# A change to a kernel

A Trainium2 kernel in raw Bass. Each change is traced through the code before it is run; then its result is given, and at the end why.

## The inputs

From the reference program:

~~~python
kernel_name = 'mk_gps_d1_gnn_r8_762b44'
~~~

The reference program's inputs, by name, type and shape:

~~~text
x: float32 [6250, 256]
src: int32 [100000]
dst: int32 [100000]
L0_gnn_fc1_w: float32 [256, 256]
L0_gnn_attn_l1: float32 [8, 32]
L0_gnn_attn_r1: float32 [8, 32]
L0_gnn_bias1: float32 [256]
L0_gnn_fc2_w: float32 [256, 256]
L0_gnn_attn_l2: float32 [1, 256]
L0_gnn_attn_r2: float32 [1, 256]
L0_gnn_bias2: float32 [256]
L0_gnn_wb0: float32 [256, 256]
L0_gnn_bb0: float32 [256]
L0_gnn_wb1: float32 [256, 512]
L0_gnn_bb1: float32 [256]
L0_mix_w_qkv: float32 [256, 768]
L0_mix_b_qkv: float32 [768]
L0_mix_norm_g: float32 [256]
L0_mix_norm_b: float32 [256]
L0_mix_w_fc1: float32 [256, 768]
L0_mix_b_fc1: float32 [768]
L0_mix_w_fc2: float32 [768, 256]
L0_mix_b_fc2: float32 [256]
L0_ffn_gate_w: float32 [256, 8]
L0_ffn_gate_b: float32 [8]
L0_ffn_w1: float32 [8, 256, 1024]
L0_ffn_b1: float32 [8, 1024]
L0_ffn_w2: float32 [8, 1024, 256]
L0_ffn_b2: float32 [8, 256]
~~~

## The kernel

This version passes the check below. Parts that the changes do not touch are left out, as marked.

~~~python
from contextlib import ExitStack
import concourse.bass as bass
from concourse import mybir
F32 = mybir.dt.float32
I32 = mybir.dt.int32
U32 = mybir.dt.uint32
BF16 = mybir.dt.bfloat16
ALU = mybir.AluOpType
ACT = mybir.ActivationFunctionType
AX = mybir.AxisListType.X
P = 128
N, D = 6250, 256
NODES_T = 125
NT = N // NODES_T
E = 100000
ET = -(-E // P)
ROWS = 112
RT = 7
ET_PAD = ROWS * RT
GROUP = 16
BATCHES = 52
# ... lines 22 to 24 left out
STEPS = (BATCHES + 2) * GROUP
# ... lines 26 to 28 left out
H1, D1 = 8, 32
# ... lines 30 to 42 left out
class Chain:
    def __init__(self, eng, sem, turn=0, per_turn=0, base=0):
        self.eng, self.sem, self.turn, self.per_turn, self.base, self.n = eng, sem, turn, per_turn, base, 0
    def done(self, ins):
        ins.then_inc(self.sem, 1)
        self.n += 1
        return self.n
    def wait(self, n=None):
        n = self.n if n is None else n
        self.eng.wait_ge(self.sem, self.turn * self.per_turn + (self.base + n))
    def wait_apart(self, hold):
        self.wait()
        self.eng.sem_inc(hold, 1)
    def close(self):
        assert self.n == self.per_turn, (self.n, self.per_turn)
        return self.base + self.n
def sb(nc, scope, name, shape, dt=F32):
    return scope.enter_context(nc.sbuf_tensor(name, list(shape), dt))
def ps(nc, scope, name, shape=(P, 512), dt=F32):
# ... lines 62 to 69 left out
def place(u, i, ring, n, ahead=0):
    return (u + ahead) % n, i * (ring // n) + (u + ahead) // n
EVEN = 112
LANDED = 32
def spread_rows(queue, to, frm, landed):
    queue.dma_start(to[0:EVEN], frm[0:EVEN]).then_inc(landed, 16)
    queue.dma_start(to[EVEN:NODES_T], frm[EVEN:NODES_T]).then_inc(landed, 16)
def of_pair(dram, p):
    return dram[bass.ds(p * 2 * NODES_T, 2 * NODES_T), :].rearrange("(k p) d -> p k d", p=NODES_T)
def walk(eng, body, ring, stops=(), between=()):
    pairs = NT // 2
    lo = 0
    for n, stop in enumerate(stops):
        with eng.Fori(lo, stop) as i:
            for u in range(ring):
                body(i * ring + u, u, i, pairs // 2)
        lo = stop
        if n < len(between) and between[n]:
            between[n](eng)
    for p in range(lo * ring, pairs):
        body(p, p % ring, p // ring, p)
class StepTables:
    def __init__(self, nc, m, scope, banks):
# ... lines 93 to 97 left out
        self.fin_b = t("fin_b", [P, ET_PAD])
        self.step_no, self.edge_t, self.node_t, self.base = [t(n, [P, RT]) for n in ("step_no", "edge_t", "node_t", "base")]
# ... lines 100 to 105 stand in the diff
        self.copied_out, self.table = s("edges_converted"), s("edge_table_stored")
        self.fin_ready, self.fin_moved, self.tiles_known = s("fin_ready"), s("fin_moved"), s("tiles_known")
        self.gathered, self.flags_made, self.stored = s("rows_of_steps_gathered"), s("flags_made"), s("step_tables_stored")
        self.turned, self.copied, self.own = s("steps_turned"), s("steps_copied"), s("steps_dve")
        self.loads = 2 * RT + 3
    def pool_start(self, pool):
# ... lines 112 to 114 left out
        pool.memset(m.ones[:, :], 1.0).then_inc(consts, 1)
        pool.memset(m.ident[:, :], 0.0).then_inc(consts, 1)
        pool.wait_ge(consts, 2)
        pool.affine_select(out=m.ident[:, :], in_=m.ident[:, :], compare_op=ALU.not_equal, fill=1.0,
                           base=0, pattern=[[-1, P]], channel_multiplier=1).then_inc(consts, 1)
        for to, pattern, base, by_lane in ((m.lane, [[0, 1]], 0, 1), (m.iota, [[1, NODES_T]], 0, 0),
                                           (self.bounds, [[NODES_T, NT - 1]], NODES_T, 0),
                                           (self.tile_no, [[ROWS, RT]], 0, 1), (self.step_no, [[P, RT]], 0, 1)):
            pool.iota(to[:, :], pattern=pattern, base=base, channel_multiplier=by_lane,
                      allow_small_or_imprecise_dtypes=True).then_inc(consts, 1)
    def pool_gather(self, pool):
# ... lines 126 to 132 left out
    def sync_load(self, sp):
# ... lines 134 to 145 left out
        row = E // P - (RT - 1) * ROWS
        sp.dma_start(ei[0:1, 0, P + 1:ROW_E], m.dst[0:WIN - 1].rearrange("(a b) -> a b", a=1)).then_inc(loaded, 16)
        sp.dma_start(ei[row:row + 1, RT - 1, 0:rest], m.src[E - rest:E].rearrange("(a b) -> a b", a=1)).then_inc(loaded, 16)
# ... lines 149 to 159 left out
    def sync_stores(self, sp):
        m, stored = self.m, self.stored
        sp.wait_ge(self.tiles_known, 1)
        sp.dma_start(m.step_node.rearrange("(c p) -> p c", p=P), self.node_i[:, :]).then_inc(stored, 16)
        sp.wait_ge(self.flags_made, 1)
        sp.dma_start(m.step_cont.rearrange("(c p) -> p c", p=P), self.cont[:, :]).then_inc(stored, 16)
        sp.dma_start(m.step_link.rearrange("(c p) s -> p c s", p=P), self.link[:, :, :]).then_inc(stored, 16)
        whole = STEPS // P
# ... lines 168 to 184 stand in the diff
        me.done(dve.tensor_copy(self.ef[:, :, :], self.ei[:, :, :]))
        me.wait()
# ... lines 187 to 197 left out
        me = self.me
# ... lines 199 to 212 left out
    def vector_flags(self, dve):
        me = self.me
        rows, dl, flag, link, inside, cont = self.rows, self.dl, self.flag, self.link, self.inside, self.cont
        dve.wait_ge(self.gathered, 16 * RT)
# ... lines 217 to 242 left out
    def tensor_turn(self, pe):
        pe.wait_ge(self.gathered, 16 * RT)
        pe.wait_ge(self.flags_made, 1)
        for q in range(2 * RT):
# ... lines 247 to 250 left out
            pe.transpose(self.tp[q % 4][:, 0:w], (self.rows[0:w, c, 0:P], self.dl[0:w, c, :])[q % 2],
                         self.m.ident[0:w, 0:w]).then_inc(self.turned, 1)
class WeightFold:
    def __init__(self, nc, m, scope, banks, pair):
# ... lines 255 to 258 left out
        s = m.sem
        self.loaded, self.iota_done, self.turned = s("weights_loaded"), s("weights_iota"), s("weights_turned")
        self.copied, self.own, self.folded, self.ready = s("weights_copied"), s("weights_dve"), s("weights_folded"), s("weights_ready")
# ... lines 262 to 268 left out
            for c in range(4):
                self.blocks.append((raw[:, r, 3 * D + c * P:3 * D + c * P + P], m.wb1T[:, c, r * P:r * P + P]))
# ... lines 271 to 277 stand in the diff
                 for k, name in enumerate(["L0_gnn_fc1_w", "L0_gnn_wb0", "L0_gnn_fc2_w"])]
        pairs += [(raw[:, :, 3 * D:5 * D], io["L0_gnn_wb1"].rearrange("(r p) c -> p r c", p=P)),
                  (self.wqkv[:, :, :], io["L0_mix_w_qkv"].rearrange("(r p) c -> p r c", p=P))]
        pairs += [(self.att[:, :, k], io[name].rearrange("h d -> (h d)").rearrange("(r p) -> p r", p=P))
                  for k, name in enumerate(["L0_gnn_attn_l1", "L0_gnn_attn_r1", "L0_gnn_attn_l2", "L0_gnn_attn_r2"])]
        pairs += [(to, io[name].rearrange("(a b) -> a b", a=1).to_broadcast([P, w]))
# ... lines 284 to 290 stand in the diff
        for to, frm in pairs:
            queue.dma_start(to, frm).then_inc(self.loaded, 16)
    def pool_start(self, pool):
        m, done = self.m, self.iota_done
# ... lines 295 to 298 left out
    def tensor(self, pe):
        raw, tp, fp = self.raw, self.tp, self.fp
        pe.wait_ge(self.loaded, 16 * self.loads)
        for q, (frm, _to) in enumerate(self.blocks):
            if q >= 4:
                pe.wait_ge(self.copied, q - 3)
            pe.transpose(tp[q % 4][:, 0:P], frm, self.m.ident[:, :]).then_inc(self.turned, 1)
# ... lines 306 to 312 left out
    def vector(self, dve):
        m, mask, head_of, spread, fp = self.m, self.mask, self.head_of, self.spread, self.fp
        me = Chain(dve, self.own)
        dve.wait_ge(self.loaded, 16 * self.loads)
# ... lines 317 to 329 left out
        for q, (_frm, to) in enumerate(self.blocks):
# ... lines 331 to 340 left out
def prepare(nc, m):
    W = 2 * NODES_T
    PAIRS = NT // 2
    with ExitStack() as scope:
# ... lines 345 to 349 left out
        xn = sb(nc, scope, "xn", [NODES_T, 2, 2, D + 1])
# ... lines 351 to 354 left out
        pG = [ps(nc, scope, f"pG{k}") for k in range(2)]
        banks = [pA[0][0], pA[0][1], pA[1][0], pA[1][1]]
        steps = StepTables(nc, m, scope, banks)
        fold = WeightFold(nc, m, scope, banks, pT)
        s = m.sem
        x_in = [s(f"x_loaded{u}") for u in range(4)]
        x_used, var_ready, rstd_ready, xn_ready, xn_used = s("x_used"), s("var_ready"), s("rstd_ready"), s("xn_ready"), s("xn_used")
        xT_done, xT_ready, proj_done, psum_used = s("xT_done"), s("xT_ready"), s("proj_done"), s("proj_psum_used")
        sent = [s(f"proj_sent{u}") for u in range(2)]
        xn_sent = [s(f"xn_sent{u}") for u in range(2)]
        xT_sent = [s(f"xT_sent{u}") for u in range(2)]
        own, own_act, base_ready, summed = s("proj_dve"), s("proj_act"), s("proj_base"), s("gram_copied")
        with nc.Block() as block:
            @block.sync
            def _(sp):
                def load(p, u):
                    spread_rows(sp, xt[:, u], of_pair(m.x, p), x_in[u])
                def turn(p, u, i, at):
# ... lines 373 to 375 left out
                    sp.wait_ge(xn_ready, p + 1)
                    spread_rows(sp, of_pair(m.xn_d, p), xn[:, u % 2, :, 0:D], xn_sent[u % 2])
# ... lines 378 to 388 stand in the diff
                    for done, each in ((sent[u], LANDED), (xn_sent[u], LANDED), (xT_sent[u], 16)):
                        sp.wait_ge(done, each * n + each)
            @block.gpsimd
            def _(pool):
                steps.pool_start(pool)
                fold.pool_start(pool)
                pool.memset(xn[:, :, :, D:D + 1], 1.0).then_inc(base_ready, 1)
                pool.memset(stage[:, :, :, 0:H1 * (D1 + 1)], 1.0).then_inc(base_ready, 1)
                pool.wait_ge(fold.iota_done, 2)
                def turn(p, u, i, at):
                    pool.wait_ge(var_ready, p + 1)
                    pool.tensor_tensor(rstd[:, u, :], var[:, u, :], m.half[0:NODES_T, :].to_broadcast([NODES_T, 2]), ALU.pow
# ... lines 401 to 407 stand in the diff
                    for done, each in ((sent[u], LANDED), (xn_sent[u], LANDED), (xT_sent[u], 16)):
                        dve.sem_inc(done, each)
                dve.sem_inc(x_used, 1)
                dve.sem_inc(xn_used, 2)
                def moments(me, p, u, fill, v):
                    dve.wait_ge(x_in[u], LANDED * fill + LANDED)
                    for k in range(2):
                        me.done(dve.bn_stats(stats[:, k, :], xt[:, u, k, :]))
                    me.wait_apart(m.hold)
# ... lines 417 to 420 left out
                def turn(p, u, i, at):
# ... lines 422 to 428 left out
                    dve.wait_ge(xn_sent[v], LANDED * place(u, i, 4, 2)[1] + LANDED)
# ... lines 430 to 440 left out
                dve.wait_ge(base_ready, 2)
                walk(nc.vector, turn, 4, (1, 2, 6), (steps.vector_steps, steps.vector_flags))
# ... lines 443 to 449 stand in the diff
                fold.tensor(pe)
# ... lines 451 to 454 left out
                def turn_and_sum(p, u):
                    pe.wait_ge(xn_ready, p + 1)
                    for k in range(2):
                        for c in range(2):
                            ins = pe.transpose(pT[u][:, k * W + c * NODES_T:k * W + (c + 1) * NODES_T],
                                               xn[:, u, k, c * P:c * P + P], m.ident[0:NODES_T, 0:NODES_T])
# ... lines 461 to 467 stand in the diff
                    if more:
                        turn_and_sum(p + 1, 1 - u)
                    pe.wait_ge(xT_ready, p + 1)
                    pe.wait_ge(psum_used, p + 1)
# ... lines 472 to 475 left out
                    ins.then_inc(proj_done, 1)
                turn_and_sum(0, 0)
                over_pairs(nc.tensor, turn)
                pe.wait_ge(psum_used, PAIRS + 2)
                steps.tensor_turn(pe)
            @block.scalar
            def _(act):
                fold.load(act)
                def take_turned(p, u, fill):
                    act.wait_ge(xT_done, p + 1)
                    act.wait_ge(xT_sent[u], 16 * fill + 16)
                    act.copy(xT[:, u].rearrange("p k n -> p (k n)"), pT[u][:, 0:2 * W]).then_inc(xT_ready, 1)
                def turn(p, u, i, more):
# ... lines 489 to 491 left out
                    act.wait_ge(proj_done, p + 1)
                    act.wait_ge(sent[u], LANDED * i + LANDED)
                    for k in range(2):
                        got = pA[u][k][0:NODES_T, :]
# ... lines 496 to 500 left out
                    act.sem_inc(psum_used, 1)
# ... lines 502 to 534 left out
class SkipBeside(Beside):
    FIRST = BATCHES - 8
# ... lines 537 to 540 left out
        self.pZ = ps(nc, scope, "skip_pZ")
# ... lines 542 to 546 left out
        self.inn, self.sent = [s(f"skip_xT_in{u}") for u in range(2)], s("skip_sent")
        self.done, self.ready, self.zeroed = s("skip_done"), s("skip_ready"), s("expert_rows_zeroed")
        self.loaded, self.mul, self.took, self.own = s("mix_loaded"), s("mix_mul"), s("mix_took"), s("mix_dve")
        self.mx_ready, self.exp_done = s("mix_mx"), s("mix_exp")
    def load(self, sp, t, u):
        sp.dma_start(self.xT[:, u, :], self.m.xT_d[bass.ds(t * P, P), :]).then_inc(self.inn[u], 16)
# ... lines 553 to 555 left out
    def sync_start(self, sp):
        m, loaded = self.m, self.loaded
        flat = lambda name: m.io[name].rearrange("(r p) -> p r", p=P)
        sp.dma_start(m.wf1[:, :, :], m.io["L0_mix_w_fc1"].rearrange("(r p) c -> p r c", p=P)).then_inc(loaded, 16)
        sp.dma_start(m.wf2[:, :, :], m.io["L0_mix_w_fc2"].rearrange("(r p) c -> p r c", p=P)).then_inc(loaded, 16)
# ... lines 561 to 563 left out
        sp.dma_start(self.bqT[:, :], m.io["L0_mix_b_qkv"][0:D].rearrange("(r p) -> p r", p=P)).then_inc(loaded, 16)
# ... lines 565 to 575 left out
    def sync_end(self, sp):
        sp.wait_ge(self.loaded, 96)
        sp.wait_ge(self.sent, LANDED * NT + LANDED)
        sp.wait_ge(self.zeroed, 16 * NT)
    def attend(self, pe, at):
        m, to, n = self.m, self.pZ, at - self.FIRST
        G, Wk, Wv = m.gram, m.wkv[:, :, 0:D], m.wkv[:, :, D:2 * D]
# ... lines 583 to 585 left out
        if n:
# ... lines 587 to 593 stand in the diff
                    pe.matmul(to[:, c * D:c * D + D], G[:, r, c * P:c * P + P], Wv[:, r, :], start=(r == 0), stop=False)
                ins = pe.matmul(to[:, c * D:c * D + D], self.srow[:, c * P:c * P + P], bv, start=False, stop=True)
# ... lines 596 to 622 left out
    def vector_start(self, dve):
        self.me = Chain(dve, self.own)
        dve.sem_inc(self.sent, LANDED)
    def vector_end(self, dve, j, at):
        n, m, me, got = at - self.FIRST, self.m, self.me, self.pZ
# ... lines 628 to 630 left out
        if n == 4:
# ... lines 632 to 634 left out
            for c in range(2):
                for h in range(2):
                    lo = 64 * h
                    me.done(dve.tensor_scalar(BD[lo:lo + 64, c, lo:lo + 64], L[lo:lo + 64, c, :], sm[lo:lo + 64, c:c + 1],
                                              None, ALU.mult))
# ... lines 640 to 645 stand in the diff
        if n == 2:
# ... lines 647 to 675 left out
    def tensor(self, pe, b, j, at, k):
# ... lines 677 to 681 left out
        to = self.pZ[0:NODES_T, part * D:part * D + D]
        if k == 2:
            pe.wait_ge(self.inn[at % 2], j * 16 + 16)
# ... lines 685 to 694 left out
    def scalar_late(self, act, b, j, at):
        if at < NT:
            act.wait_ge(self.done, b + 1)
            act.wait_ge(self.sent, b * LANDED + LANDED)
            act.copy(self.out[:, :], self.pZ[0:NODES_T, :]).then_inc(self.ready, 1)
class MixerBeside(Beside):
    PAIRS = NT // 2
    def __init__(self, nc, m, scope):
        W = 2 * NODES_T
        t = lambda n, shape: sb(nc, scope, "mix_" + n, shape)
# ... lines 705 to 711 stand in the diff
        s = m.sem
        self.inn, self.used, self.sent = s("mix_in"), s("mix_in_used"), s("mix_sent")
        self.rows_spread, self.xf_done = s("mix_rows_spread"), s("xf_done")
# ... lines 715 to 721 stand in the diff
        sp.dma_start(self.xT[:, :, :].rearrange("p k w -> p (k w)").rearrange("p (k w) -> p k w", k=2),
                     m.xT_d[bass.ds(p * 2 * P, 2 * P), :].rearrange("(k p) d -> p k d", p=P)).then_inc(self.inn, 16)
# ... lines 724 to 728 left out
    def sync(self, sp, b, j, at):
# ... lines 730 to 735 stand in the diff
    def sync_end(self, sp):
        sp.wait_ge(self.sent, LANDED * self.PAIRS)
    def gpsimd(self, pool, p):
        pool.wait_ge(self.var_ready, p + 1)
        pool.sem_inc(self.m.hold, 1)
        pool.tensor_tensor(self.rstd[:, :], self.var[:, :], self.m.half[0:NODES_T, :].to_broadcast([NODES_T, 2]), ALU.pow
                           ).then_inc(self.rstd_ready, 1)
    def center(self, dve, p):
        r, flat = self.r, lambda a: a.rearrange("p k d -> p (k d)")
        me = Chain(dve, self.own, p, 6)
        dve.wait_ge(self.xf_done, p + 1)
# ... lines 747 to 753 stand in the diff
        me.wait_apart(self.m.hold)
# ... lines 755 to 757 left out
        me.close()
# ... lines 759 to 765 stand in the diff
        if at % 2 == 0 and at // 2 < self.PAIRS:
            dve.wait_ge(self.rstd_ready, j + 1)
            for k in range(2):
                dve.tensor_scalar(self.hn[:, k, :], self.r[:, k, :], self.mv[:, k, 0:1], self.rstd[:, k:k + 1],
                                  ALU.subtract, ALU.mult).then_inc(self.hn_ready, 1)
    def vector_end(self, dve, j, at):
        if at % 2 == 0 and 1 <= at // 2 <= self.PAIRS:
            dve.wait_ge(self.fc2_done, j)
            dve.wait_ge(self.kept, j + 1)
# ... lines 775 to 784 stand in the diff
    def attend(self, pe, p, k, c):
        ins = pe.matmul(self.pX[0:NODES_T, k * D:k * D + D], self.xT[:, k, c * NODES_T:(c + 1) * NODES_T],
                        self.m.wx[:, c, :], start=(c == 0), stop=(c == 1))
# ... lines 788 to 797 stand in the diff
                self.attend(pe, 0, k, c)
    def tensor(self, pe, b, j, at, k):
        W = 2 * NODES_T
        pairs = self.PAIRS
        if at % 2 == 0:
# ... lines 803 to 820 left out
            if at // 2 + 1 < pairs and k >= 12:
                if k == 12:
                    pe.wait_ge(self.inn, j * (LANDED + 16) + 2 * (LANDED + 16))
                    pe.wait_ge(self.hT_ready, j + 1)
                self.attend(pe, j + 1, (k - 12) // 2, k % 2)
        elif at // 2 < pairs and 1 <= k <= 6:
            q = k - 1
            if q == 0:
                pe.wait_ge(self.hT_ready, j + 1)
                if at // 2 >= 1:
                    pe.wait_ge(self.out_ready, j)
# ... lines 832 to 845 left out
def convolve(nc, m, name, heads, width, table, er, acc, degree, with_mixer):
    H, C = heads, width + 1
# ... lines 848 to 851 left out
    with ExitStack() as scope:
        def t(n, shape, dt=F32):
            return sb(nc, scope, f"{name}_{n}", shape, dt)
# ... lines 855 to 874 left out
        met = t("met", [H, 2, 2 * GROUP + 2])
# ... lines 876 to 878 left out
        scale = t("scale", [NODES_T, H])
# ... lines 880 to 896 left out
        agg_done, add_done, own, parts_ready = s("agg_done"), s("add_done"), s("own"), s("parts_ready")
# ... lines 898 to 900 left out
        FIRST, TAIL = 2, 6
# ... lines 902 to 912 left out
        with nc.Block() as block:
            @block.sync
            def _(sp):
# ... lines 916 to 919 left out
                def load_flags(n, u):
                    frm = m.step_flag[bass.ds(n * GROUP, GROUP), 0:H, :].rearrange("s h e -> (s h) e") if H == H1 else \
# ... lines 922 to 982 left out
            def _(act):
# ... lines 984 to 989 left out
                def one_hot_nodes(me, par, fill):
                    def near():
                        act.wait_ge(loaded[par], fill * 16 + 16)
                        me.done(act.activation(dl_b[:, par, :], dl_b[:, par, :], ACT.Abs, bias=m.lane[:, :],
                                               scale=-1.0))
# ... lines 995 to 1000 left out
                def one_hot_edges(me, n, q):
# ... lines 1002 to 1004 left out
                    for k in range(q * CHUNK, (q + 1) * CHUNK):
                        me.done(act.activation(hot[:, k, :], m.iota[:, :], ACT.Abs,
                                               bias=m.dl_all[:, bass.ds(n * GROUP + k, 1)], scale=-1.0))
# ... lines 1008 to 1061 left out
            def _(dve):
# ... lines 1063 to 1170 left out
                def turn(b, u, i, at):
# ... lines 1172 to 1178 left out
                    fill = after(u, i, 1, 6, 2)[1]
# ... lines 1180 to 1192 left out
                    scaled = me.done(dve.tensor_tensor(part, part, scale[:, :].rearrange("p (h a) -> p h a", a=1)
# ... lines 1194 to 1312 left out
def finish_first(nc, m):
    W = 2 * NODES_T
    PAIRS = NT // 2
    with ExitStack() as scope:
        z = sb(nc, scope, "z", [NODES_T, 4, 2, 2, D])
        inv = sb(nc, scope, "inv", [NODES_T, NT, H1])
# ... lines 1319 to 1367 stand in the diff
                start.done(dve.tensor_scalar(m.norm[:, :], acc[:, :, H1 * C1], 1.0, None, ALU.max))
                start.wait()
# ... lines 1370 to 1375 stand in the diff
                        me.done(dve.scalar_tensor_tensor(z[:, q, k, 0, :], z[:, q, k, 0, :], m.norm[:, bass.ds(p * 2 + k, 1)],
                                                         m.bias_b[0:NODES_T, 0, :], ALU.mult, ALU.add))
# ... lines 1378 to 1382 left out
                            ALU.mult))
                    me.wait()
# ... lines 1385 to 1401 stand in the diff
                walk(nc.vector, turn, 4, (5,))
            @block.tensor
            def _(pe):
# ... lines 1405 to 1411 left out
                def turn(p, u, i, at):
                    v = u % 2
                    if at + 1 < PAIRS:
# ... lines 1415 to 1421 stand in the diff
                            pe.matmul(pA[v][k][0:NODES_T, 0:D + 2], lhs(c), m.w2e[:, c, :], start=(c == 0), stop=(c == 1))
                        for c in range(2):
                            ins = pe.matmul(pZ[v][0:NODES_T, k * D:k * D + D], lhs(c), m.wb1T[:, 2 + c, :],
                                            start=(c == 0), stop=(c == 1))
                    ins.then_inc(proj_done, 1)
                turn_h(0, 0)
                walk(nc.tensor, turn, 4, (5,))
# ... lines 1429 to 1434 stand in the diff
                def turn(p, u, i, at):
                    me = Chain(act, own_act, p, 6)
# ... lines 1437 to 1442 stand in the diff
                        me.done(act.copy(stage[:, v, k, 0:D], pA[v][k][0:NODES_T, 0:D]))
# ... lines 1444 to 1447 left out
                    act.sem_inc(psum_used, 1)
# ... lines 1449 to 1460 stand in the diff
        xn_all = sb(nc, scope, "xn_all", [NODES_T, NT, D])
# ... lines 1462 to 1472 left out
        before = sb(nc, scope, "before", [NODES_T, NT, EXPERTS])
# ... lines 1474 to 1476 left out
        kept = sb(nc, scope, "kept", [NODES_T, NT])
# ... lines 1478 to 1483 left out
        s = m.sem
        inn = [s(f"route_in{u}") for u in range(4)]
        used, var_ready, rstd_ready, xn_ready = s("route_used"), s("route_var"), s("route_rstd"), s("route_xn")
        xT_done, xT_ready, gate_done, own = s("route_xT_done"), s("route_xT_ready"), s("gate_done"), s("route_dve")
# ... lines 1488 to 1492 left out
        with nc.Block() as block:
            @block.sync
# ... lines 1495 to 1502 stand in the diff
                def turn(p, u, i, more):
# ... lines 1504 to 1517 left out
            def _(dve):
# ... lines 1519 to 1522 left out
                start.wait()
# ... lines 1524 to 1541 stand in the diff
                        me.done(dve.bn_stats(stats[:, k, :], m.acc[:, bass.ds(p * 2 + k, 1), 0:D].rearrange("p a d -> p (a d)")))
                    me.wait_apart(m.hold)
# ... lines 1544 to 1547 left out
                def normalise(me, p, v):
                    dve.wait_ge(rstd_ready, p + 1)
                    dve.wait_ge(xn_used, p + 1)
                    for k in range(2):
                        me.done(dve.tensor_scalar(xn[:, v, k, :], m.acc[:, bass.ds(p * 2 + k, 1), 0:D].rearrange("p a d -> p (a d)"),
                                                  mv[:, v, k, 0:1], rstd[:, v, k:k + 1], ALU.subtract, ALU.mult))
# ... lines 1554 to 1560 stand in the diff
                    me.close()
# ... lines 1562 to 1685 left out
def experts(nc, m):
    HT = 4
    W = HT * NODES_T
    FQ = FF // P
    with ExitStack() as scope:
        xr = sb(nc, scope, "xr", [NODES_T, 2, HT, D])
# ... lines 1692 to 1699 left out
        pF = [ps(nc, scope, f"eF{k}") for k in range(4)]
# ... lines 1701 to 1703 left out
        x_in = [s(f"expert_x{u}") for u in range(2)]
# ... lines 1705 to 1708 left out
        sent = [s(f"expert_sent{u}") for u in range(2)]
# ... lines 1710 to 1795 left out
def combine(nc, m, out):
    K = 5
    with ExitStack() as scope:
        at = sb(nc, scope, "read_now", [NODES_T, 2, K], I32)
# ... lines 1800 to 1804 left out
        moved, scaled, done, own, zero_made = s("read_moved"), s("y_scaled"), s("combined"), s("combine_dve"), s("zero_made")
        y_in = [s(f"y_in{u}") for u in range(2)]
        sent = [s(f"out_sent{u}") for u in range(2)]
# ... lines 1808 to 1811 left out
        with nc.Block() as block:
# ... lines 1813 to 1844 left out
            def _(dve):
# ... lines 1846 to 1848 left out
                def turn(n, u, i):
# ... lines 1850 to 1858 left out
                    me.wait_apart(m.hold)
                    me.done(dve.copy_predicated(y, mask[:, :, :], clipped[:, :, :]))
                    me.wait()
                    dve.tensor_tensor(y, y, m.acc[:, bass.ds(n * K, K), 0:D], ALU.add).then_inc(done, 1)
# ... lines 1863 to 1866 left out
def gps_layer(nc, io, out):
    with ExitStack() as ctx:
        def dram(name, shape, dt=F32):
            return nc.dram_tensor(name, shape, dt, kind="Internal").ap()
# ... lines 1871 to 1880 left out
        m.sem = new_sem
        m.io = io
# ... lines 1883 to 1888 left out
        m.step_flag = dram("step_flag", [STEPS, H1, P + 1])
        m.step_link = dram("step_link", [RT * P, 2])
        m.step_node = dram("step_node", [RT * P], I32)
# ... lines 1892 to 1898 stand in the diff
        m.ybuf = dram("ybuf", [EXPERTS * SLOTS, D])
        t = lambda name, shape, dt=F32: sb(nc, ctx, name, shape, dt)
        m.ident, m.ones, m.lane, m.iota = t("ident", [P, P]), t("ones", [P, P]), t("lane", [P, 1]), t("iota", [P, NODES_T])
# ... lines 1902 to 1904 left out
        m.norm = t("norm", [NODES_T, NT])
        m.wb0T, m.wb1T, m.w2e = t("wb0T", [P, 2, D]), t("wb1T", [P, 4, D]), t("w2e", [P, 2, D + 2])
        m.er1, m.er2 = t("er1", [NODES_T, NT, H1]), t("er2", [NODES_T, NT, 1])
        m.brow, m.bias_b = t("brow", [1, 6, D]), t("bias_b", [P, 2, D])
# ... lines 1909 to 1911 left out
        m.hold = once("hold")
        ctx.enter_context(nc.allow_non_contiguous_dma(reason="small vectors, laid out by partition once"))
        m.acc = t("acc", [NODES_T, NT, H1 * C1 + 1])
# ... lines 1915 to 1934 left out
def kernel(**inputs):
# ... lines 1936 to 1940 left out
    arrays, io = {}, {}
    for name in _INS:
        a = _np.ascontiguousarray(inputs[name])
        arrays[f"in_{name}_dram"] = a
        io[name] = nc.dram_tensor(f"in_{name}_dram", a.shape, _mybir.dt.from_np(a.dtype), kind="ExternalInput").ap()
# ... lines 1946 to 1949 left out
~~~

## The check

Each version is built for the chip and then run in the instruction-level simulator with its race detector on. The run must end, and the outputs must be finite and agree with the reference within bounds. A version can fail by a data race, a semaphore race, a deadlock, NaN or inf, wrong values, a read of memory that it has not written, or a refusal by the build. The simulator fills memory that was never written with NaN and refuses most reads of bytes that still belong to an earlier tile.

## Change 1, to the kernel above

~~~diff
--- before.py
+++ after.py
@@ -100,6 +100,7 @@
         self.edge_i, self.node_i = t("edge_i", [P, RT], I32), t("node_i", [P, RT], I32)
         self.rows, self.dl, self.dl16 = t("rows", [P, RT, ROW_E]), t("dl", [P, RT, P]), t("dl16", [P, RT, P], BF16)
         self.flag, self.link = t("flag", [P, RT, P + 1]), t("link", [P, RT, 2])
+        self.flag8, self.flags_ready, self.flags_sent = t("flag8", [P, 2, H1, P + 1]), m.sem("step_flags_ready"), [m.sem(f"step_flags_sent{u}") for u in range(2)]
         self.cont, self.inside = t("cont", [P, RT]), t("inside", [P, 2, RT])
         s = m.sem
         self.loaded, self.consts, self.padded = s("edges_loaded"), s("consts_made"), s("pads_written")
@@ -168,17 +169,26 @@
         part = STEPS - whole * P
         sp.dma_start(m.step_dl[0:whole * P].rearrange("(c p) e -> p c e", p=P), self.dl16[:, 0:whole, :]).then_inc(stored, 16)
         sp.dma_start(m.step_dl[whole * P:STEPS], self.dl16[0:part, whole, :]).then_inc(stored, 16)
-        for c in range(whole + 1):
-            w = min(P, STEPS - c * P)
-            sp.dma_start(m.step_flag[c * P:c * P + w], self.flag[0:w, c, :].rearrange("p (a e) -> p a e", a=1)
-                         .to_broadcast([w, H1, P + 1])).then_inc(stored, 16)
+    def pool_flags(self, pool, c):
+        if c == 0:
+            pool.wait_ge(self.flags_made, 1)
+        if c >= 2:
+            pool.wait_ge(self.flags_sent[c % 2], 16 * (c // 2))
+        pool.tensor_copy(self.flag8[:, c % 2], self.flag[:, c, :].rearrange("p (a e) -> p a e", a=1)
+                         .to_broadcast([P, H1, P + 1])).then_inc(self.flags_ready, 1)
+    def sync_flags(self, sp, c):
+        w = min(P, STEPS - c * P)
+        sp.wait_ge(self.flags_ready, c + 1)
+        sp.dma_start(self.m.step_flag[c * P:c * P + w], self.flag8[0:w, c % 2]).then_inc(self.flags_sent[c % 2], 16)
     def sync_end(self, sp):
         m, stored, whole = self.m, self.stored, STEPS // P
-        sp.wait_ge(stored, 16 * (6 + whole))
+        sp.wait_ge(stored, 16 * 5)
         sp.dma_start(m.node_tab[:, :], m.step_node[0:STEPS].rearrange("(a b) -> a b", a=1)).then_inc(stored, 16)
         sp.dma_start(m.cont_dl[:, :], bass.AP(tensor=m.step_cont.tensor, offset=0,
                                               ap=[[0, H1], [GROUP, BATCHES + 2]])).then_inc(stored, 16)
-        sp.wait_ge(stored, 16 * (8 + whole))
+        sp.wait_ge(stored, 16 * 7)
+        for u in range(2):
+            sp.wait_ge(self.flags_sent[u], 16 * ((whole + 2 - u) // 2))
     def vector_ends(self, dve):
         me = self.me = Chain(dve, self.own)
         dve.wait_ge(self.loaded, 16 * self.loads)
@@ -271,7 +281,7 @@
         for r in range(2):
             for c in range(2):
                 self.blocks.append((self.wqkv[:, r, c * P:c * P + P], m.wqT[:, c, r * P:r * P + P]))
-        self.loads = 17
+        self.loads = 16
     def load(self, queue):
         m, io, raw = self.m, self.m.io, self.raw
         pairs = [(raw[:, :, k * D:k * D + D], io[name].rearrange("(r p) c -> p r c", p=P))
@@ -284,7 +294,7 @@
                   for to, name, w in ((m.bias_b[:, 0, :], "L0_gnn_bias1", D), (m.bias_b[:, 1, :], "L0_gnn_bias2", D),
                                       (m.gate_bb[:, :], "L0_ffn_gate_b", EXPERTS))]
         pairs += [(m.brow[:, k, :], io[name].rearrange("(a b) -> a b", a=1))
-                  for k, name in enumerate(["L0_gnn_bb0", "L0_gnn_bb1", "L0_mix_b_fc2"])]
+                  for k, name in enumerate(["L0_gnn_bb0", "L0_gnn_bb1"])]
         pairs += [(m.brow[:, 3:6, :], io["L0_mix_b_qkv"].rearrange("(a k b) -> a k b", a=1, k=3)),
                   (m.gate_w[:, :, :], io["L0_ffn_gate_w"].rearrange("(r p) c -> p r c", p=P))]
         assert len(pairs) == self.loads
@@ -378,11 +388,13 @@
                     sp.wait_ge(xT_ready, p + 1)
                     sp.dma_start(m.xT_d[bass.ds(p * 2 * P, 2 * P), :].rearrange("(k p) d -> p k d", p=P), xT[:, u % 2]
                                  ).then_inc(xT_sent[u % 2], 16)
+                    if isinstance(p, int) and 0 <= p - 11 < RT:
+                        steps.sync_flags(sp, p - 11)
                 steps.sync_load(sp)
                 for p in range(3):
                     load(p, p)
                 steps.sync_tables(sp)
-                walk(nc.sync, turn, 4, (2, 5), (steps.sync_stores,))
+                walk(nc.sync, turn, 4, (2,), (steps.sync_stores,))
                 steps.sync_end(sp)
                 for u in range(2):
                     n = (PAIRS + 1 - u) // 2
@@ -401,7 +413,9 @@
                                        ).then_inc(rstd_ready, 1)
                     pool.tensor_copy(m.acc[:, bass.ds(p * 2, 2), :].rearrange("p k c -> p (k c)"),
                                      m.zeros[0:NODES_T, 0:1].to_broadcast([NODES_T, 2 * (H1 * C1 + 1)]))
-                walk(nc.gpsimd, turn, 2, (3, 12), (steps.pool_gather,))
+                    if isinstance(p, int) and 0 <= p - 10 < RT:
+                        steps.pool_flags(pool, p - 10)
+                walk(nc.gpsimd, turn, 2, (3, 5), (steps.pool_gather,))
             @block.vector
             def _(dve):
                 for u in range(2):
@@ -443,7 +457,7 @@
                 steps.vector_turned(dve)
                 dve.wait_ge(xn_used, PAIRS + 2)
                 for c in range(2):
-                    dve.tensor_copy(m.gram[:, c, :], pG[c][:, 0:D + 1]).then_inc(summed, 1)
+                    dve.tensor_copy(m.gram[:, c, c * P:D + 1], pG[c][:, c * P:D + 1]).then_inc(summed, 1)
             @block.tensor
             def _(pe):
                 pe.wait_ge(steps.consts, 3)
@@ -461,7 +475,7 @@
                     ins.then_inc(xT_done, 1)
                     for k in range(2):
                         for c in range(2):
-                            ins = pe.matmul(pG[c][:, 0:D + 1], xn[:, u, k, c * P:c * P + P], xn[:, u, k, :], start=False,
+                            ins = pe.matmul(pG[c][:, c * P:D + 1], xn[:, u, k, c * P:c * P + P], xn[:, u, k, c * P:D + 1], start=False,
                                             stop=False, skip_group_check=True)
                     ins.then_inc(xn_used, 1)
                 def turn(p, u, i, more):
@@ -587,7 +601,8 @@
             pe.wait_ge(self.took, n)
         if n == 0:
             for c in range(2):
-                ins = pe.transpose(to[0:1, c * P:c * P + P], G[:, c, D:D + 1], m.ident[:, :])
+                pe.transpose(to[0:1, c * P:c * P + P], G[:, c, D:D + 1], m.ident[:, :])
+            ins = pe.transpose(to[:, D:D + P], G[:, 0, P:D], m.ident[:, :])
         if n == 1:
             for c in range(2):
                 for r in range(2):
@@ -640,6 +655,7 @@
         dve.wait_ge(self.mul, n + 1)
         if n == 0:
             me.done(dve.tensor_copy(self.srow[:, :], got[0:1, 0:D]))
+            me.done(dve.tensor_copy(m.gram[:, 1, 0:P], got[:, D:D + P]))
             me.done(dve.memset(self.nrow[:, :], float(N)))
         if n == 1:
             me.done(dve.tensor_copy(self.U[:, :, :].rearrange("p c d -> p (c d)"), got[:, :]))
@@ -705,7 +721,7 @@
         self.m = m
         self.xn, self.xT, self.r = t("xn", [NODES_T, 2, D]), t("xT", [P, 2, W]), t("r", [NODES_T, 2, D])
         self.hn, self.hT, self.gT = t("hn", [NODES_T, 2, D]), t("hT", [P, 2, W]), t("gT", [P, 6, W])
-        self.o, self.bias = t("o", [NODES_T, 2, D]), t("bias", [NODES_T, 2, D])
+        self.o, self.bias = t("o", [NODES_T, 2, D]), t("bias", [NODES_T, D])
         self.stats, self.mv = t("stats", [NODES_T, 2, 6]), t("mv", [NODES_T, 2, 2])
         self.var, self.rstd = t("var", [NODES_T, 2]), t("rstd", [NODES_T, 2])
         self.pX, self.pF = ps(nc, scope, "mix_pX"), [ps(nc, scope, f"mix_pF{k}") for k in range(2)]
@@ -715,7 +731,7 @@
         self.var_ready, self.rstd_ready, self.hn_ready = s("mix_var"), s("mix_rstd"), s("hn_ready")
         self.hT_done, self.hT_ready = s("hT_done"), s("hT_ready")
         self.fc1_done, self.gelu_done, self.fc2_done = s("fc1_done"), s("gelu_done"), s("fc2_done")
-        self.kept, self.out_ready, self.own = s("mix_kept"), s("mix_out_ready"), s("mixer_dve")
+        self.kept, self.out_ready, self.own, self.base_in = s("mix_kept"), s("mix_out_ready"), s("mixer_dve"), s("mix_base_in")
     def load(self, sp, p):
         m, W = self.m, 2 * NODES_T
         spread_rows(sp, self.xn[:, :, :], of_pair(m.xn_d, p), self.inn)
@@ -730,6 +746,10 @@
         if at % 2 == 0 and 1 <= at // 2 <= self.PAIRS:
             sp.wait_ge(self.out_ready, j)
             spread_rows(sp, of_pair(self.m.mix_d, j - 1), self.o[:, :, :], self.sent)
+        if at % 2 == 1 and at // 2 < self.PAIRS:
+            if at // 2 >= 1:
+                sp.wait_ge(self.sent, j * LANDED)
+            spread_rows(sp, self.o[:, :, :], of_pair(self.m.base_d, j), self.base_in)
         if at % 2 == 1 and at // 2 + 2 < self.PAIRS:
             sp.wait_ge(self.used, j + 2)
             self.load(sp, j + 2)
@@ -747,7 +767,7 @@
         me.done(dve.tensor_tensor(flat(r[:, :, :]), flat(self.xn[:, :, :]), self.pX[0:NODES_T, :], ALU.add))
         me.wait()
         dve.sem_inc(self.used, 1)
-        me.done(dve.tensor_tensor(r[:, :, :], r[:, :, :], self.bias[:, 0:1, :].to_broadcast([NODES_T, 2, D]), ALU.add))
+        me.done(dve.tensor_tensor(r[:, :, :], r[:, :, :], self.bias[:, :].rearrange("p (a d) -> p a d", a=1).to_broadcast([NODES_T, 2, D]), ALU.add))
         me.wait()
         for k in range(2):
             me.done(dve.bn_stats(self.stats[:, k, :], r[:, k, :]))
@@ -759,7 +779,7 @@
         dve.tensor_scalar(self.var[:, :], self.mv[:, :, 1], EPS, None, ALU.add).then_inc(self.var_ready, 1)
     def vector_start(self, dve):
         dve.wait_ge(self.rows_spread, 1)
-        dve.tensor_copy(self.bias[:, :, :].rearrange("p k d -> p (k d)"), self.pF[0][0:NODES_T, :]).then_inc(self.kept, 1)
+        dve.tensor_copy(self.bias[:, :], self.pF[0][0:NODES_T, 0:D]).then_inc(self.kept, 1)
         dve.wait_ge(self.kept, 1)
         self.center(dve, 0)
     def vector_middle(self, dve, j, at):
@@ -775,10 +795,8 @@
             dve.tensor_tensor(self.o[:, :, :].rearrange("p k d -> p (k d)"), self.o[:, :, :].rearrange("p k d -> p (k d)"),
                               self.pF[0][0:NODES_T, :], ALU.add).then_inc(self.out_ready, 1)
         if at % 2 == 1 and at // 2 < self.PAIRS:
-            if at // 2 >= 1:
-                dve.wait_ge(self.sent, j * LANDED)
-            dve.tensor_tensor(self.o[:, :, :], self.r[:, :, :], self.bias[:, 1:2, :].to_broadcast([NODES_T, 2, D]), ALU.add
-                              ).then_inc(self.kept, 1)
+            dve.wait_ge(self.base_in, j * LANDED + LANDED)
+            dve.tensor_tensor(self.o[:, :, :], self.r[:, :, :], self.o[:, :, :], ALU.add).then_inc(self.kept, 1)
             if at // 2 + 1 < self.PAIRS:
                 dve.wait_ge(self.kept, j + 2)
                 self.center(dve, j + 1)
@@ -788,10 +806,8 @@
         if (k, c) == (1, 1):
             ins.then_inc(self.xf_done, 1)
     def tensor_start(self, pe):
-        for k, row in enumerate((3, 2)):
-            ins = pe.matmul(self.pF[0][0:NODES_T, k * D:k * D + D], self.m.ones[0:1, 0:NODES_T], self.m.brow[:, row, :],
-                            start=True, stop=True)
-        ins.then_inc(self.rows_spread, 1)
+        pe.matmul(self.pF[0][0:NODES_T, 0:D], self.m.ones[0:1, 0:NODES_T], self.m.brow[:, 3, :], start=True, stop=True
+                  ).then_inc(self.rows_spread, 1)
         pe.wait_ge(self.inn, LANDED + 16)
         for k in range(2):
             for c in range(2):
@@ -1319,49 +1335,68 @@
         h = sb(nc, scope, "h", [NODES_T, 2, 2, D])
         hT = sb(nc, scope, "hT", [P, 2, 2, W])
         stage = sb(nc, scope, "stage2", [NODES_T, 2, 2, ROW2])
-        z1n = sb(nc, scope, "z1n", [NODES_T, 2, 2, D])
+        base = sb(nc, scope, "base_rows", [NODES_T, 2, 2, D])
+        xr = sb(nc, scope, "x_again", [NODES_T, 4, 2, D])
+        bias, bias_in = sb(nc, scope, "late_bias", [NODES_T, D]), m.sem("late_bias_in")
         pT = [ps(nc, scope, f"qT{k}") for k in range(2)]
         pA = [[ps(nc, scope, f"qA{k}{j}") for j in range(2)] for k in range(2)]
         pZ = [ps(nc, scope, f"qZ{k}") for k in range(2)]
         inn = [m.sem(f"skip_in{u}") for u in range(4)]
         h_ready, hT_done, hT_ready = m.sem("h1_ready"), m.sem("h1T_done"), m.sem("h1T_ready")
-        proj_done, z1_ready, psum_used = m.sem("second_done"), m.sem("z1_ready"), m.sem("second_psum_used")
+        proj_done, base_ready, psum_used = m.sem("second_done"), m.sem("base_ready"), m.sem("second_psum_used")
+        x_in = [m.sem(f"x_again_in{u}") for u in range(4)]
+        norm_ready, z1_scaled, biased, rest_ready = m.sem("norm_ready"), m.sem("z1_scaled"), m.sem("x_biased"), m.sem("rest_ready")
         sent = [m.sem(f"second_sent{u}") for u in range(2)]
-        z1_sent = [m.sem(f"z1_sent{u}") for u in range(2)]
+        base_sent = [m.sem(f"base_sent{u}") for u in range(2)]
         own, own_act, ones_in = m.sem("finish_first_dve"), m.sem("finish_first_act"), m.sem("second_ones")
         with nc.Block() as block:
             @block.sync
             def _(sp):
                 def load(p, u):
                     spread_rows(sp, z[:, u].rearrange("p k j d -> p k (j d)"), of_pair(m.z_d, p), inn[u])
+                    spread_rows(sp, xr[:, u], of_pair(m.x, p), x_in[u])
                 def turn(p, u, i, at):
-                    sp.wait_ge(z1_ready, p + 3)
-                    spread_rows(sp, of_pair(m.z1_d2, p), z1n[:, u % 2], z1_sent[u % 2])
+                    sp.wait_ge(base_ready, p + 3)
+                    spread_rows(sp, of_pair(m.base_d, p), base[:, u % 2], base_sent[u % 2])
                     if at + 4 < PAIRS:
                         load(p + 4, u)
-                for p in range(4):
+                load(0, 0)
+                sp.dma_start(bias[:, :], m.io["L0_mix_b_fc2"].rearrange("(a b) -> a b", a=1).to_broadcast([NODES_T, D])
+                             ).then_inc(bias_in, 16)
+                for p in range(1, 4):
                     load(p, p)
                 walk(nc.sync, turn, 4, (5,))
                 for u in range(2):
                     n = (PAIRS + 1 - u) // 2
                     sp.wait_ge(sent[u], LANDED * n + LANDED)
-                    sp.wait_ge(z1_sent[u], LANDED * n + LANDED)
+                    sp.wait_ge(base_sent[u], LANDED * n + LANDED)
             @block.gpsimd
             def _(pool):
                 pool.memset(stage[:, :, :, :], 1.0).then_inc(ones_in, 1)
                 def turn(p, u, i, at):
+                    pool.wait_ge(x_in[u], LANDED * i + LANDED)
+                    pool.sem_inc(m.hold, 1)
+                    pool.tensor_tensor(xr[:, u], xr[:, u], bias[:, :].rearrange("p (a d) -> p a d", a=1).to_broadcast([NODES_T, 2, D]),
+                                       ALU.add).then_inc(biased, 1)
+                    pool.wait_ge(z1_scaled, p * 2 + 2)
+                    pool.wait_ge(biased, p + 2)
+                    pool.sem_inc(m.hold, 1)
+                    pool.tensor_tensor(xr[:, u], xr[:, u], z[:, u, :, 1, :], ALU.add).then_inc(rest_ready, 1)
                     pool.wait_ge(h_ready, p + 1)
                     pool.sem_inc(m.hold, 1)
                     pool.tensor_copy(m.acc[:, bass.ds(p * 2, 2), 0:C2],
                                      m.zeros[0:NODES_T, 0:C2].rearrange("p (a c) -> p a c", a=1).to_broadcast([NODES_T, 2, C2]))
+                pool.wait_ge(bias_in, 16)
+                pool.tensor_tensor(bias[:, :], bias[:, :], m.bias_b[0:NODES_T, 1, :], ALU.add).then_inc(biased, 1)
+                pool.wait_ge(biased, 1)
                 walk(nc.gpsimd, turn, 4, (5,))
             @block.vector
             def _(dve):
                 start = Chain(dve, own)
-                dve.sem_inc(z1_ready, 2)
+                dve.sem_inc(base_ready, 2)
                 for u in range(2):
                     dve.sem_inc(sent[u], LANDED)
-                    dve.sem_inc(z1_sent[u], LANDED)
+                    dve.sem_inc(base_sent[u], LANDED)
                 acc = m.acc[:, :, :]
                 start.done(dve.tensor_scalar(inv[:, :, :], acc[:, :, 0:H1 * C1].rearrange("p t (h c) -> p t h c", h=H1)[:, :, :, D1],
                                              1e-30, None, ALU.max))
@@ -1370,6 +1405,7 @@
                 start.done(dve.reciprocal(inv[:, :, :], inv[:, :, :]))
                 start.done(dve.reciprocal(m.norm[:, :], m.norm[:, :]))
                 start.wait()
+                dve.sem_inc(norm_ready, 1)
                 def finish(me, p, q, fill, v):
                     dve.wait_ge(inn[q], LANDED * fill + LANDED)
                     for k in range(2):
@@ -1385,17 +1421,19 @@
                     dve.tensor_tensor(h[:, v], h[:, v], z[:, q, :, 0, :], ALU.add).then_inc(h_ready, 1)
                 def turn(p, u, i, at):
                     more = at + 2 < PAIRS
-                    me = Chain(dve, own, p, 5 if more else 1, start.n if more else start.n + 4 * (PAIRS - 2))
+                    me = Chain(dve, own, p, 6 if more else 2, start.n if more else start.n + 4 * (PAIRS - 2))
                     v, fill = place(u, i, 4, 2)
                     if more:
                         dve.wait_ge(hT_done, p + 1)
                         finish(me, p + 2, *place(u, i, 4, 4, 2), v)
                     dve.wait_ge(proj_done, p + 1)
-                    dve.wait_ge(z1_sent[v], fill * LANDED + LANDED)
-                    me.done(dve.tensor_tensor(z1n[:, v], z[:, u, :, 1, :],
-                                              pZ[v][0:NODES_T, :].rearrange("p (k d) -> p k d", k=2), ALU.add))
+                    dve.wait_ge(base_sent[v], fill * LANDED + LANDED)
+                    dve.wait_ge(rest_ready, p + 1)
+                    for k in range(2):
+                        me.done(dve.scalar_tensor_tensor(base[:, v, k, :], pZ[v][0:NODES_T, k * D:k * D + D],
+                                                         m.norm[:, bass.ds(p * 2 + k, 1)], xr[:, u, k, :], ALU.mult, ALU.add))
                     me.wait()
-                    dve.sem_inc(z1_ready, 1)
+                    dve.sem_inc(base_ready, 1)
                     me.close()
                 for p in range(2):
                     finish(start, p, p, 0, p)
@@ -1415,7 +1453,7 @@
                         turn_h(p + 1, 1 - v)
                     pe.wait_ge(hT_ready, p + 1)
                     pe.wait_ge(psum_used, p + 1)
-                    pe.wait_ge(z1_ready, p + 1)
+                    pe.wait_ge(base_ready, p + 1)
                     for k in range(2):
                         lhs = lambda c: hT[:, v, c, k * NODES_T:(k + 1) * NODES_T]
                         for c in range(2):
@@ -1429,6 +1467,11 @@
             @block.scalar
             def _(act):
                 act.wait_ge(ones_in, 1)
+                def scale_skip(p, u, fill):
+                    act.wait_ge(inn[u], LANDED * fill + LANDED)
+                    for k in range(2):
+                        act.activation(z[:, u, k, 1, :], z[:, u, k, 1, :], ACT.Copy, scale=m.norm[:, bass.ds(p * 2 + k, 1)]
+                                       ).then_inc(z1_scaled, 1)
                 def take_turned(p, u):
                     act.wait_ge(hT_done, p + 1)
                     act.activation(hT[:, u].rearrange("p c n -> p (c n)"), pT[u][:, 0:2 * W], ACT.Relu).then_inc(hT_ready, 1)
@@ -1437,6 +1480,7 @@
                     v, fill = place(u, i, 4, 2)
                     if at + 1 < PAIRS:
                         take_turned(p + 1, 1 - v)
+                        scale_skip(p + 1, *place(u, i, 4, 4, 1))
                     act.wait_ge(proj_done, p + 1)
                     act.wait_ge(sent[v], fill * LANDED + LANDED)
                     for k in range(2):
@@ -1449,12 +1493,14 @@
                     spread_rows(act, of_pair(m.tab2, p), stage[:, v], sent[v])
                     me.close()
                 act.sem_inc(psum_used, 2)
+                act.wait_ge(norm_ready, 1)
+                scale_skip(0, 0, 0)
                 take_turned(0, 0)
                 walk(nc.scalar, turn, 4, (5,))
 def route(nc, m):
     W = 2 * NODES_T
     with ExitStack() as scope:
-        tin = sb(nc, scope, "tin", [NODES_T, 4, 3, 2, D])
+        tin = sb(nc, scope, "tin", [NODES_T, 4, 2, D])
         inv = sb(nc, scope, "inv2", [NODES_T, NT])
         xn = sb(nc, scope, "xn2", [NODES_T, 2, 2, D])
         ring = sb(nc, scope, "scatter_ring", [NODES_T, 2, 5, D])
@@ -1495,8 +1541,7 @@
             def _(sp):
                 def load(p, u, i, more):
                     sp.wait_ge(used, p + 1)
-                    for k, frm in enumerate((m.x, m.mix_d, m.z1_d2)):
-                        spread_rows(sp, tin[:, u, k], of_pair(frm, p), inn[u])
+                    spread_rows(sp, tin[:, u], of_pair(m.mix_d, p), inn[u])
                 over_pairs(nc.sync, load, 4)
             @block.gpsimd
             def _(pool):
@@ -1524,18 +1569,11 @@
                 start.done(dve.reciprocal(inv[:, :], inv[:, :]))
                 start.wait()
                 def add_up(me, p, q, fill, v):
-                    dve.wait_ge(inn[q], 3 * LANDED * fill + 3 * LANDED)
+                    dve.wait_ge(inn[q], LANDED * fill + LANDED)
                     for k in range(2):
-                        me.done(dve.scalar_tensor_tensor(tin[:, q, 2, k, :], tin[:, q, 2, k, :], m.norm[:, bass.ds(p * 2 + k, 1)],
-                                                         m.bias_b[0:NODES_T, 1, :], ALU.mult, ALU.add))
-                    me.done(dve.tensor_tensor(tin[:, q, 0], tin[:, q, 0], tin[:, q, 1], ALU.add))
-                    me.wait()
-                    for k in range(2):
-                        me.done(dve.scalar_tensor_tensor(tin[:, q, 2, k, :],
-                                                         m.acc[:, bass.ds(p * 2 + k, 1), 0:D].rearrange("p a d -> p (a d)"),
-                                                         inv[:, bass.ds(p * 2 + k, 1)], tin[:, q, 2, k, :], ALU.mult, ALU.add))
-                    me.wait()
-                    me.done(dve.tensor_tensor(m.acc[:, bass.ds(p * 2, 2), 0:D], tin[:, q, 0], tin[:, q, 2], ALU.add))
+                        here = m.acc[:, bass.ds(p * 2 + k, 1), 0:D].rearrange("p a d -> p (a d)")
+                        me.done(dve.scalar_tensor_tensor(here, here, inv[:, bass.ds(p * 2 + k, 1)], tin[:, q, k, :],
+                                                         ALU.mult, ALU.add))
                     me.wait()
                     dve.sem_inc(used, 1)
                     for k in range(2):
@@ -1554,7 +1592,7 @@
                     me.wait()
                     dve.sem_inc(xn_ready, 1)
                 def turn(p, u, i, more):
-                    me = Chain(dve, own, p, 12 if more else 2, start.n if more else start.n + 10 * (NT // 2 - 1))
+                    me = Chain(dve, own, p, 8 if more else 2, start.n if more else start.n + 6 * (NT // 2 - 1))
                     if more:
                         add_up(me, p + 1, *place(u, i, 4, 4, 1), (u + 1) % 2)
                     normalise(me, p, u % 2)
@@ -1892,7 +1930,7 @@
         m.step_cont = dram("step_cont", [RT * P])
         m.tab1 = dram("tab1", [N, ROW1])
         m.tab2 = dram("tab2", [N, ROW2])
-        m.z1_d2, m.mix_d, m.xn_d = [dram(n, [N, D]) for n in ("z1_d2", "mix_d", "xn_d")]
+        m.base_d, m.mix_d, m.xn_d = [dram(n, [N, D]) for n in ("base_d", "mix_d", "xn_d")]
         m.z_d = dram("z_d", [N, 2 * D])
         m.xT_d = dram("xT_d", [NT * P, 2 * NODES_T])
         m.xbuf = dram("xbuf", [XROWS, D])
~~~

### Trace

1. The hunks, in order.
 - StepTables gains `flag8` [P,2,8,129], `flags_ready` and `flags_sent[2]`. The seven broadcast stores become `pool_flags`/`sync_flags`; `sync_end` thresholds are 5 and 7.
 - WeightFold: `loads` 17→16, and `L0_mix_b_fc2` leaves `brow`.
 - prepare: sync walk stops become (2,), pool's (3,5). The Gram matmul and copy use columns `c*P:D+1` only.
 - SkipBeside: one more transpose into `pZ[:, D:D+P]`, copied to `gram[:,1,0:P]`.
 - MixerBeside: `bias` is halved, `base_d` is loaded into `o`, new `base_in`.
 - finish_first: `base`, `xr`, `bias`, seven new single or ringed semaphore names, ACT and Pool work added, chain 5/1→6/2.
 - route: `tin` shrinks, one load, chain 12→8.
 - DRAM: `z1_d2`→`base_d`.

2. Store counts. STEPS = 54·16 = 864, so `whole` = 6, giving seven chunks, the last with w = 96. `sync_stores` still raises `stored` five times (node, cont, link, two dl): 16·5. Two more give 16·7. Even chunks number 4 = (6+2)//2 and odd ones 3 = (6+1)//2, matching the waits on `flags_sent`.

3. Do all seven chunks get issued? Pool: p 0–5, gather, p 6–9 in Fori, then `range(lo*ring, pairs)` = 10–24 as Python ints, so c = 0..6 at p = 10..16. Sync: p 0–7 in Fori, then 8–24 as ints, so c = 0..6 at p = 11..17. Inside Fori p is a register expression, and `isinstance(p, int)` skips it. The ring is guarded: c=2 waits `flags_sent[0]` ≥ 16, c=4 waits 32, c=6 waits 48; each is exactly the previous tenant's store.

4. Can this new coupling deadlock? Pool at p=10 first does its rstd and acc work, then waits `flags_made`, which DVE makes after its turn 7. DVE turn 7 normalises at most pair 9 (`place(u, i, 4, 2)`), needing Pool p=9, already issued. Pool at p=12 waits for sync turn 11, which needs `xn_ready` 12. That needs Pool p=11's rstd, which precedes. In general Pool 10+c needs sync 9+c, which needs Pool 9+c. The chain always descends, so no cycle forms.

5. Does `pool_flags` read unwritten bytes for c=6? It copies all 128 partitions of `flag[:, 6, :]`, while the old store took 96. The lines that write `flag` are left out. `link`, `cont` and `node_i` are stored whole over all RT·P rows, which suggests that the step tables are computed on 128 partitions. The printed lines do not prove it for `flag`; this stays a residual doubt.

6. Weight loads: 3+2+4+3+2+2 = 16 pairs, equal to `loads`. `brow` row 2 lost its printed reader too: `tensor_start` now uses row 3 only.

7. Gram by symmetry. For c=1 the columns are 128..256 (129 wide), rows 128..255. Column D, the row sums, remains for both c. The missing block `gram[:,1,0:P]` must equal the transpose of `G[:,0,P:D]`, which is what is transposed. n=1 reads `G[:, r, c*P:...]` with r=1, c=0, after `pe.wait_ge(self.took, n)`. The copy is counted through `me.done` beside `srow`, which n=1 already needs. The `took` increment lies in left-out lines, but it serves both copies alike. `pZ[:, D:D+P]` is disjoint from columns 0..255, and `ins` is now the last transpose; the Trainium skill states that matmuls complete in program order, so its increment covers the earlier two.

8. Algebra of the output. Before: x + (r + b_fc2 + ff) + (z1+pZ)·norm + bias2 + acc·inv. Now `xr` = x + (b_fc2+bias2) + z1·norm, `base` = pZ·norm + xr, `o` = r + base + ff, acc = acc·inv + o. The same terms, each once.

9. finish_first, semaphores. `biased`: 1 from the bias add, then turn p waits p+2: exact. `z1_scaled`: two per pair, wait 2p+2. `scale_skip(p+1, *place(u,i,4,4,1))`: u=3, i=0 gives slot 0, fill 1, which is pair 4. `x_in[u]` takes 32 per load and waits 32i+32. At p=20 static, `at+4` = 24 loads the final pair into slot 0, fill 6.

10. Is a z or xr slot overwritten early? Load p+4 waits `base_ready` p+3, i.e. DVE turn p finished after `me.wait()`. That turn waited `rest_ready` p+1, after Pool's read of z, itself after ACT's scaling. Ordered transitively. ACT writes `z[...,1,:]` and DVE's printed writes go to `z[...,0,:]`: disjoint. `m.norm` reaches ACT through `norm_ready`, issued after `start.wait()`.

11. Deadlock here? DVE turn p needs Pool p, which needs `scale_skip(p)` in ACT turn p-1 after `hT_done` p+1. That needs h(p), made in DVE turn p-2. Pool p-1 needs h(p-1). All earlier. For p=0, `scale_skip(0,0,0)` precedes the walk, waiting on `norm_ready` and the first load.

12. Chain. With `more`, 4+2 = 6; without, 2, with base start.n+4·23. At p=23: 46+92 = 138 = 23·6. Consistent. The `scalar_tensor_tensor` has one PSUM tensor input, `pZ`, and SBUF `xr`: legal by the Trainium skill, which allows one PSUM tensor input per VectorE instruction. Pool touches only SBUF.

13. Mixer. At at=2j sync sends `o` for j-1; at 2j+1 it waits `sent` ≥ 32j, then loads base into `o`. DVE waits `base_in` ≥ 32j+32 before `o = r + o`. The removed DVE wait on `sent` is thus carried by sync. Could sync block first? Its `used` wait of j+2, which needs DVE's same vector_end, stands after the base load. No cycle in the printed lines. `base_d` was drained by `base_sent` at finish_first's end.

14. route. `add_up` was 2+1+2+1 plus 4; now 2 plus 4: 6, total 8. At p=24: 48+6·24 = 192 = 24·8. `inn` gets 32 per fill. Updating `acc` in place is element for element, and `me.wait()` precedes `used` and the statistics.

15. Space. prepare gains 8,256 bytes, finish_first 9,216; Mixer and route shrink. The totals and the semaphore pool's allocator are left out, so neither can be summed.

16. Weighing. No fault follows from the printed lines. The riskiest new access is the in-place reuse of `o` as a DMA destination, closed by `sp.wait_ge(self.sent, j * LANDED)` and `dve.wait_ge(self.base_in, j * LANDED + LANDED)`. Residual doubts are the tail of `flag` at c=6 and unseen space. The forecast is a pass.

Verdict before the run: it passes the check (chance of passing: 77 in 100).

### Result

The version passed the check.

## Why change 1 passed

A near version failed with a semaphore race:

~~~text
SemaphoreRace: SP (I-293) increments semaphore 102:step_flags_sent from 16 to 32 and is not ordered after Pool (I-529)'s wait for it >= 16, which can be met by SP (I-283) (incremented it to 16) and also by this update: on hardware the wait may pass after either.
~~~

From that version to this one:

~~~diff
--- before.py
+++ after.py
@@ -101,5 +101,5 @@
         self.rows, self.dl, self.dl16 = t("rows", [P, RT, ROW_E]), t("dl", [P, RT, P]), t("dl16", [P, RT, P], BF16)
         self.flag, self.link = t("flag", [P, RT, P + 1]), t("link", [P, RT, 2])
-        self.flag8, self.flags_ready, self.flags_sent = t("flag8", [P, 2, H1, P + 1]), m.sem("step_flags_ready"), m.sem("step_flags_sent")
+        self.flag8, self.flags_ready, self.flags_sent = t("flag8", [P, 2, H1, P + 1]), m.sem("step_flags_ready"), [m.sem(f"step_flags_sent{u}") for u in range(2)]
         self.cont, self.inside = t("cont", [P, RT]), t("inside", [P, 2, RT])
         s = m.sem
@@ -174,5 +174,5 @@
             pool.wait_ge(self.flags_made, 1)
         if c >= 2:
-            pool.wait_ge(self.flags_sent, 16 * (c - 1))
+            pool.wait_ge(self.flags_sent[c % 2], 16 * (c // 2))
         pool.tensor_copy(self.flag8[:, c % 2], self.flag[:, c, :].rearrange("p (a e) -> p a e", a=1)
                          .to_broadcast([P, H1, P + 1])).then_inc(self.flags_ready, 1)
@@ -180,5 +180,5 @@
         w = min(P, STEPS - c * P)
         sp.wait_ge(self.flags_ready, c + 1)
-        sp.dma_start(self.m.step_flag[c * P:c * P + w], self.flag8[0:w, c % 2]).then_inc(self.flags_sent, 16)
+        sp.dma_start(self.m.step_flag[c * P:c * P + w], self.flag8[0:w, c % 2]).then_inc(self.flags_sent[c % 2], 16)
     def sync_end(self, sp):
         m, stored, whole = self.m, self.stored, STEPS // P
@@ -188,5 +188,6 @@
                                               ap=[[0, H1], [GROUP, BATCHES + 2]])).then_inc(stored, 16)
         sp.wait_ge(stored, 16 * 7)
-        sp.wait_ge(self.flags_sent, 16 * (1 + whole))
+        for u in range(2):
+            sp.wait_ge(self.flags_sent[u], 16 * ((whole + 2 - u) // 2))
     def vector_ends(self, dve):
         me = self.me = Chain(dve, self.own)
~~~

The ring `flag8` has two slots, and its reuse could most easily have broken. Pool refills a slot at chunk c after `pool.wait_ge(self.flags_sent[c % 2], 16 * (c // 2))`: 16 at c = 2 and 3, 32 at c = 4 and 5, 48 at c = 6. The next increment of that same semaphore is chunk c's own store. That store stands behind `sp.wait_ge(self.flags_ready, c + 1)`, which Pool raises only with the copy after its wait. So a single increment can meet each wait.

The near version kept one semaphore and waited `16 * (c - 1)`. At c = 2 that is 16, while chunk 1's store needs only `flags_ready` 2, so nothing orders it after Pool's wait or after chunk 0's increment. The message gives SP (I-283) 0→16, SP (I-293) 16→32 and Pool (I-529) waiting for 16; likely these are the stores of chunks 0 and 1 and the wait of c = 2.

The rule that decides is the message's: an increment that can meet a wait and is ordered neither after that wait nor after the increments the wait counts. The Trainium skill's page on DMA agrees: two DMAs in flight that share a semaphore can satisfy a wait before the earlier has landed, and it advises one semaphore per in-flight slot. On a chip Pool could then overwrite slot 0 while it is still being read (not run).

The trace in hindsight. The forecast was right. Step 3 decided it: "each is exactly the previous tenant's store"; it did not ask which other increment could meet the wait, and step 16 named the mixer's `o` as riskiest instead. Step 4, "normalises at most pair 9 (`place(u, i, 4, 2)`)", is a bound that holds but is loose: `ahead` is 0, so at turn 7 (u = 3, i = 1) that call gives slot 1, fill 3, which is pair 7; the no-cycle result stands. Step 1, "seven new single or ringed semaphore names", is false: six are new (`late_bias_in`, `x_again_in`, `norm_ready`, `z1_scaled`, `x_biased`, `rest_ready`), and two replace `z1_ready` and `z1_sent`. Steps 5, 7 and 15 rested on left-out lines; the pass settles, for this check, the tail of `flag`, the `took` ordering and the space.

To carry over. When a change puts DMA stores of a multi-slot ring behind a semaphore, list every increment that can be in flight at each wait; give each slot its own semaphore unless the next store is ordered after that wait or after the increments it counts.
